# A change to a kernel

A Trainium2 kernel in raw Bass. Each change is traced through the code before it is run; then its result is given, and at the end why.

## The inputs

From the reference program:

~~~python
kernel_name = 'mk_gnn_resnorm_d2_gnn_r8_8c7efd'
~~~

The reference program's inputs, by name, type and shape:

~~~text
x: float32 [6250, 160]
src: int32 [200000]
dst: int32 [200000]
edge_attr_4: float32 [200000, 4]
edge_attr_8: float32 [200000, 8]
node_vec1: float32 [6250, 1]
L0_gnn_W_sc_s: float32 [64, 64]
L0_gnn_W_sc_v: float32 [32, 32]
L0_gnn_W1_s: float32 [64, 64]
L0_gnn_W1_v: float32 [32, 32]
L0_gnn_W2_s: float32 [96, 64]
L0_gnn_W2_v: float32 [96, 32]
L0_gnn_W3: float32 [96, 1]
L0_gnn_fcW1: float32 [8, 64]
L0_gnn_fcW2: float32 [64, 192]
L1_gnn_W1: float32 [64, 64]
L1_gnn_W2: float32 [32, 64]
L1_gnn_W3: float32 [64, 32]
L1_gnn_W4: float32 [32, 32]
L1_gnn_W5: float32 [32, 32]
L1_gnn_Ws: float32 [64, 64]
L1_gnn_Wv: float32 [32, 32]
~~~

## The kernel

This version passes the check below. Parts that the changes do not touch are left out, as marked.

~~~python
from contextlib import ExitStack
import numpy as np
import concourse.bass as bass
from concourse import mybir
ALU = mybir.AluOpType
ACT = mybir.ActivationFunctionType
F32 = mybir.dt.float32
I32 = mybir.dt.int32
AX = mybir.AxisListType
P = 128
NODES, EDGES = 6250, 200000
MUL0, MUL1 = 64, 32
D = MUL0 + 3 * MUL1
NY = 4
RAD, HID = 8, 64
WNUM = 2 * MUL0 + 2 * MUL1
CH = 7
CHUNK = CH * P
NCH = -(-EDGES // CHUNK)
RING = 4
assert NCH % RING == 0
TILES = NCH * CH
EPAD = TILES * P
WIN = P // NY
FRONT = (CH + 1) // 2
SPAN = FRONT * P
G = 7
NT = -(-NODES // P)
NG = NT // G
assert NG * G == NT
LOOPS = NCH // RING
ROW = NY * D
BLOCKS = ROW // P
PIECE = 512
TOTAL_ROWS = (LOOPS - 1) * PIECE
BATCH = 5
EARLY, LATE = 2, (LOOPS - 1) // BATCH - 2
EARLY_NODES = EARLY * BATCH * PIECE // NY
assert TOTAL_ROWS >= (NODES + WIN) * NY
PROD = 2 * D
OUTS = (1 + D, D)
INV3, INV6 = 1 / np.sqrt(3.0), 1 / np.sqrt(6.0)
MIX = 1 / np.sqrt(MUL0 + MUL1)
C1 = np.sqrt(3.0 / (MUL0 + 2 * MUL1))
LIN_S, LIN_V = 1 / np.sqrt(MUL0), 1 / np.sqrt(MUL1)
NEIGHBORS = 10.0
EPS = 1e-5
TURN = 2 * np.pi
TURN_HI = 6.28125
TURN_MID = float(np.float32(TURN - TURN_HI))
TURN_LO = float(TURN - TURN_HI - TURN_MID)
ROUND = 1.5 * 2.0**23
PI_IN = 3.1415925
def load_and_embed(nc, io, keep):
    with ExitStack() as ctx:
        def sb(name, shape, dt=F32):
            return ctx.enter_context(nc.sbuf_tensor(name, shape, dt))
        def sem(name):
            return ctx.enter_context(nc.semaphore(name))
        xt_a = sb("xt_a", [P, 2, G * P])
        xt_b = sb("xt_b", [MUL1, 2, G * P])
        embed_a = sb("embed_a", [P, 2, P])
        embed_b = sb("embed_b", [MUL1, 2, MUL1])
        map0_scale = sb("map0_scale", [P, BLOCKS, 1])
        dst_int = sb("dst_int", [P, TILES], I32)
        dst_chunks = sb("dst_chunks", [NCH // 2, 2, CHUNK], I32)
        range_rows = sb("range_rows", [NCH // 2, 2, 2], I32)
        least = sb("least", [P, 2, 2 * LOOPS])
        banks = ctx.enter_context(nc.psum_tensor("embed_banks", [P, G, 512], F32))
        embed_in = sem("embed_in")
        embed_scaled = sem("embed_scaled")
        weights_in = sem("weights_in")
        attr_in = sem("attr_in")
        xt_in = [sem("xt_in_even"), sem("xt_in_odd")]
        embedded = sem("embedded")
        rows_out = sem("rows_out")
        self_out = sem("self_out")
        rows_stored = sem("rows_stored")
        zeros_made = sem("zeros_made")
        chunks_in = sem("chunks_in")
        ranges_made = sem("ranges_made")
        ranges_stored = sem("ranges_stored")
        ranges_in = sem("ranges_in")
        dst_in = sem("dst_in")
        src_in = sem("src_in")
        y_in = sem("y_in")
        block = ctx.enter_context(nc.Block())
        def over_groups(eng, step):
            with eng.Fori(0, NG // 2) as i:
                for h in range(2):
                    step(i * 2 + h, i, h)
            step(NG - 1, NG // 2, 0)
        weights = (("map0", keep["map0"]), ("map0_scale", map0_scale), ("fc1", keep["fc1"]), ("fc2", keep["fc2"]),
                   ("node_of_column", keep["node_of_column"]), ("identity", keep["identity"]),
                   ("harmonic_mask", keep["harmonic_mask"]))
        @block.sync
        def _(sp):
            def load_columns(g, h):
                cols = bass.ds(g * (G * P), G * P)
                sp.dma_start(xt_a[:, h, :], io["x_t"][0:P, cols]).then_inc(xt_in[h], 16)
                sp.dma_start(xt_b[:, h, :], io["x_t"][P:D, cols]).then_inc(xt_in[h], 16)
            def store_rows(g):
                sp.wait_ge(rows_out, g * G + G)
                sp.dma_start(keep["src_table"].rearrange("(t p) f -> p t f", p=P)[:, bass.ds(g * G, G), :],
                             keep["rows"][:, bass.ds(g * G, G), :]).then_inc(rows_stored, 16)
            sp.dma_start(embed_a[:], io["embed_a"]).then_inc(embed_in, 16)
            sp.dma_start(embed_b[:], io["embed_b"]).then_inc(embed_in, 16)
            load_columns(0, 0)
            sp.dma_start(keep["attr"][:], io["attr"]).then_inc(attr_in, 16)
            load_columns(1, 1)
            for name, place in weights:
                sp.dma_start(place[:], io[name]).then_inc(weights_in, 16)
            with sp.Fori(0, (NG - 3) // 2) as i:
                for h in range(2):
                    g = i * 2 + h
                    sp.wait_ge(embedded, g * G + G)
                    load_columns(g + 2, h)
                    store_rows(g)
            sp.wait_ge(embedded, (NG - 2) * G)
            load_columns(NG - 1, 0)
            for g in (NG - 3, NG - 2, NG - 1):
                store_rows(g)
            sp.wait_ge(rows_stored, 16 * NG)
        @block.tensor
        def _(pe):
            pe.wait_ge(embed_scaled, 2)
            def embed_group(g, i, h):
                pe.wait_ge(xt_in[h], i * 32 + 32)
                for t in range(G):
                    pe.wait_ge(self_out, g * G + (t + 1))
                    out = banks[:, t, 0:2 * D].rearrange("p (a f) -> p a f", a=2)
                    cols = slice(t * P, t * P + P)
                    pe.matmul(out[:, :, 0:P], xt_a[:, h, cols], embed_a[:], start=True, stop=True)
                    pe.matmul(out[:, :, P:], xt_b[:, h, cols], embed_b[:], start=True, stop=True).then_inc(embedded, 1)
            over_groups(pe, embed_group)
        @block.scalar
        def _(act):
            def clear(k):
                rows = keep["total0"][k * (BATCH * PIECE):(k + 1) * (BATCH * PIECE), :]
                act.dma_start(rows.rearrange("(k p r) f -> p k (r f)", p=P, r=PIECE // P),
                              keep["zeros"][:].unsqueeze(1).broadcast_to([P, BATCH, PIECE // P * D])
                              ).then_inc(keep["early_zeros"], 16)
            act.wait_ge(zeros_made, 1)
            act.wait_ge(xt_in[1], 32)
            clear(0)
            act.wait_ge(attr_in, 16)
            with act.Fori(0, NG) as g:
                for t in range(G):
                    n = g * G + t
                    act.wait_ge(embedded, n + 1)
                    nc.scalar.activation(keep["rows"][:, bass.ds(n, 1), :].rearrange("p t f -> p (t f)"),
                                         banks[:, t, 0:D], ACT.Copy, scale=keep["attr"][:, bass.ds(n, 1)]
                                         ).then_inc(rows_out, 1)
            for k in range(1, EARLY):
                clear(k)
        @block.vector
        def _(dve):
            nc.vector.memset(keep["zeros"][:], 0.0).then_inc(zeros_made, 1)
            nc.vector.memset(least[:], float(NODES))
            dve.sem_inc(self_out, G)
            dve.wait_ge(embed_in, 32)
            nc.vector.tensor_scalar(embed_a[0:MUL0], embed_a[0:MUL0], float(LIN_S), None, ALU.mult)
            nc.vector.tensor_scalar(embed_a[MUL0:], embed_a[MUL0:], float(LIN_V), None,
                                    ALU.mult).then_inc(embed_scaled, 1)
            nc.vector.tensor_scalar(embed_b[:], embed_b[:], float(LIN_V), None, ALU.mult).then_inc(embed_scaled, 1)
            dve.wait_ge(chunks_in, 16)
            nc.vector.tensor_reduce(range_rows[:, :, 0], dst_chunks[:], AX.X, ALU.min)
            nc.vector.tensor_reduce(range_rows[:, :, 1], dst_chunks[:], AX.X, ALU.max).then_inc(ranges_made, 1)
            dve.wait_ge(attr_in, 16)
            def take_self(groups):
                with dve.Fori(*groups) as g:
                    for t in range(G):
                        n = g * G + t
                        dve.wait_ge(rows_out, n + 1)
                        nc.vector.tensor_scalar(keep["sc"][:, bass.ds(n, 1), :].rearrange("p t f -> p (t f)"),
                                                banks[:, t, D:2 * D], keep["attr"][:, bass.ds(n, 1)], None,
                                                ALU.mult).then_inc(self_out, 1)
            take_self((0, 3))
            dve.wait_ge(ranges_in, 16)
            nc.vector.tensor_copy(keep["first_node"][:], keep["ranges"][:].rearrange("p (c r) -> p c r", r=2)[:, :, 0])
            dve.drain()
            nc.vector.tensor_reduce(least[:, 0, 0:LOOPS], keep["first_node"][:].rearrange("p (l r) -> p l r", r=RING),
                                    AX.X, ALU.min)
            reach, at = 1, 0
            while reach < LOOPS:
                dve.drain()
                nc.vector.tensor_tensor(least[:, 1 - at, 0:LOOPS], least[:, at, 0:LOOPS],
                                        least[:, at, reach:reach + LOOPS], ALU.min)
                reach, at = 2 * reach, 1 - at
            for first, then in ((1 / P, -(P - 1) / (2 * P)), (1.0, ROUND), (1.0, -ROUND)):
                dve.drain()
                nc.vector.tensor_scalar(least[:, at, 0:LOOPS], least[:, at, 0:LOOPS], first, then, ALU.mult, ALU.add)
            dve.drain()
            nc.vector.tensor_copy(keep["ready"][:], least[:, at, 0:LOOPS])
            take_self((3, 5))
            dve.wait_ge(dst_in, 16)
            nc.vector.tensor_copy(keep["dst"][:], dst_int[:])
            dve.wait_ge(weights_in, 16 * len(weights))
            nc.vector.tensor_scalar(keep["fc2"][:], keep["fc2"][:], float(1 / np.sqrt(HID)), None, ALU.mult)
            nc.vector.tensor_tensor(keep["map0"][:], keep["map0"][:],
                                    map0_scale[:].broadcast_to([P, BLOCKS, OUTS[0]]), ALU.mult)
            dve.drain()
            nc.vector.tensor_scalar(keep["map0"][:, :, 0:1], keep["map0"][:, :, 0:1], 0.1, None, ALU.mult)
            take_self((5, NG))
        @block.gpsimd
        def _(pool):
            pool.dma_start(dst_chunks[:], io["dst_chunks"]).then_inc(chunks_in, 16)
            pool.dma_start(keep["src"][:], io["src"]).then_inc(src_in, 16)
            pool.dma_start(dst_int[:], io["dst"]).then_inc(dst_in, 16)
            pool.wait_ge(ranges_made, 1)
            pool.dma_start(keep["range_table"].rearrange("a (p q) -> (a p) q", q=4),
                           range_rows[:].rearrange("p a b -> p (a b)")).then_inc(ranges_stored, 16)
            pool.wait_ge(ranges_stored, 16)
            pool.dma_start(keep["ranges"][:], keep["range_table"].broadcast_to([P, 2 * NCH])).then_inc(ranges_in, 16)
            for part in range(2):
                pool.wait_ge(embedded, (part + 2) * G)
                half = slice(part * (TILES // 2), (part + 1) * (TILES // 2))
                pool.dma_start(keep["y"][:, half, :], io["y"][:, half, :]).then_inc(y_in, 16)
            pool.wait_ge(src_in, 16)
            pool.wait_ge(dst_in, 16)
            pool.wait_ge(ranges_in, 16)
            pool.wait_ge(y_in, 32)
def sum_over_edges(nc, io, keep, layer, result=None):
    weighted = layer == 0
    table = keep["src_table"] if weighted else keep["x1_table"]
    total = keep["total0"] if weighted else keep["total1"]
    width = PROD if weighted else D
    with ExitStack() as ctx:
        def sb(name, shape, dt=F32):
            return ctx.enter_context(nc.sbuf_tensor(f"{name}{layer}", shape, dt))
        def sem(name):
            return ctx.enter_context(nc.semaphore(f"{name}{layer}"))
        def psum(name, shape):
            return ctx.enter_context(nc.psum_tensor(f"{name}{layer}", shape, F32))
# ... lines 235 to 243 left out
        moments = sb("moments", [P, 2])
        norm = sb("norm", [P, 4])
        window = psum("window", [P, 512])
        turn_bank = psum("turn_bank", [P, 512])
# ... lines 248 to 282 left out
        zeros_in_loop = sem("zeros_in_loop")
        next_zeros = sem("next_zeros")
# ... lines 285 to 289 left out
        NB = len(banks_of)
        def node_counter(eng, name):
            counter = eng.alloc_register(f"{name}{layer}")
            eng.reg_mov(counter, 0)
            return counter
        def tile_of(eng, counter):
            return eng.snap(counter, min_val=0, max_val=NT - 1)
        def if_ready(eng, i, counter, work):
            ready = eng.value_load(keep["ready"][0:1, bass.ds(i, 1)])
            tile = tile_of(eng, counter)
            with eng.If(ready > tile):
                work(tile)
                eng.reg_add(counter, counter, 1)
        def if_begun(eng, begun, counter, work):
            first, tile = eng.snap(begun), tile_of(eng, counter)
            with eng.If(first > tile):
                work(tile)
                eng.reg_add(counter, counter, 1)
        def over_rest(eng, counter, *works):
            with eng.Fori(tile_of(eng, counter), NT) as tile:
                for work in works:
                    work(tile)
        def over_chunks(eng, step):
            with eng.Fori(0, NCH // RING - 1) as i:
                for h in range(RING):
                    step(i * RING + h, i, h)
            for h in range(RING):
                step(NCH - RING + h, NCH // RING - 1, h)
        def is_last(c, ahead):
            return isinstance(c, int) and c + ahead >= NCH
        def lap(i, h, ring):
            return i * (RING // ring) + (h // ring + 1)
        def bounds(eng, c, addressed=False):
            known = dict(min_val=0, max_val=NODES - 1) if addressed else {}
            lo = eng.value_load(keep["ranges"][0:1, bass.ds(c * 2, 1)], **known)
            hi = eng.value_load(keep["ranges"][0:1, bass.ds(c * 2 + 1, 1)], **known)
            return lo, hi
        def stage_indices(copy, c, h):
            copy(indices[:, h, :], keep["src"][:, bass.ds(c * CH, CH)]).then_inc(indices_ready, 1)
        @block.gpsimd
        def _(pool):
            def gather(c, h):
                pool.wait_ge(indices_ready, c + 1)
                pool.sem_inc(gathers_begun, 1)
                for k in range(CH):
                    pool.indirect_dma_start(
                        gathered[:, h, k, :], None, table,
                        bass.IndirectOffsetOnAxis(indices[:, h, k:k + 1], axis=0),
                    ).then_inc(rows_in[h], 16)
            for c in range(RING):
                gather(c, c)
            def gather_ahead(c, i, h):
                if is_last(c, RING):
                    return
                if weighted:
                    pool.wait_ge(w_used, (c + 1) * NB)
                else:
                    pool.wait_ge(chunk_begun, c + 2)
                gather(c + RING, h)
            over_chunks(pool, gather_ahead)
        @block.sync
        def _(sp):
            passes = sp.alloc_register(f"sp_passes{layer}")
            sp.reg_mov(passes, 0)
            if weighted:
                sp.wait_ge(keep["early_zeros"], 16 * EARLY)
            sp.dma_start(slab[:], total[0:P, :]).then_inc(slab_stored, 16)
            begun = node_counter(sp, "sp_begun")
            def load_node(tile):
                n = sp.snap(passes)
                sp.wait_ge(slab_stored, n * 16 + 16)
                sp.sem_inc(totals_complete, 1)
                sp.wait_ge(transposed, tile + 1)
                sp.dma_start(sums[:], total[0:NT * P * NY, :].rearrange("(t p d) f -> t p (d f)", p=P, d=NY)[
                    bass.ds(tile, 1)].rearrange("t p f -> p (t f)")).then_inc(sums_in, 16)
            def add_windows(c, early=False):
                lo, hi = bounds(sp, c, addressed=True)
                if early:
                    with sp.If(hi >= EARLY_NODES - WIN):
                        sp.wait_ge(zeros_in_loop, 16 * LATE)
                        sp.sem_inc(late_rows_seen, 1)
                with sp.Fori(lo, hi + 1, WIN) as base:
                    n = sp.snap(passes)
                    rows = total[bass.ds(base * NY, P), :]
                    sp.wait_ge(slab_stored, n * 16 + 16)
                    sp.dma_start(slab[:], rows).then_inc(slab_in, 16)
                    sp.wait_ge(window_added, n + 2)
                    sp.dma_start(rows, slab[:]).then_inc(slab_stored, 16)
                    sp.reg_add(passes, passes, 1)
            def loop_step(i, early=False):
                if_ready(sp, i, begun, load_node)
                for h in range(RING):
                    add_windows(i * RING + h, early)
            if weighted:
                with sp.Fori(0, LATE) as i:
                    loop_step(i, early=True)
                sp.wait_ge(zeros_in_loop, 16 * LATE)
            with sp.Fori(LATE if weighted else 0, LOOPS) as i:
                loop_step(i)
            over_rest(sp, begun, load_node)
            n = sp.snap(passes)
            sp.wait_ge(slab_stored, n * 16 + 16)
            sp.sem_inc(all_stored, 1)
        @block.tensor
        def _(pe):
            def make_hidden(c, i, h):
                pe.wait_ge(radial_in[h % 2], lap(i, h, 2) * 32)
                if not (isinstance(c, int) and c == 0):
                    pe.wait_ge(hid_active, c)
                pe.matmul(hid_bank[:, 0:SPAN], keep["fc1"][:], radial[:, h % 2, :],
                          start=True, stop=True).then_inc(hid_ready, 1)
            def make_weights(c):
                pe.wait_ge(hid_active, c + 1)
                for banks, tiles in (((0, 1), (0, 4, 1, 5)), ((2, 3), (6, 2, 3))):
                    if not (isinstance(c, int) and c == 0):
                        pe.wait_ge(w_used, (c - 1) * NB + (banks[1] + 1))
                    for k in tiles:
                        b = next(b for b in banks if k in banks_of[b])
                        j = banks_of[b].index(k)
                        part = slice(0, HID) if k < FRONT else slice(HID, 2 * HID)
                        at = k % FRONT * P
                        mm = pe.matmul(w_banks[:, b, j * WNUM:(j + 1) * WNUM], hidden[part, at:at + P],
                                       keep["fc2"][part, :], start=True, stop=True)
                        if k == banks_of[b][-1]:
                            mm.then_inc(w_ready, 1)
            passes = pe.alloc_register(f"pe_passes{layer}")
            pe.reg_mov(passes, 0)
            def sum_windows(c, i, h):
                if not weighted:
                    pe.wait_ge(rows_in[h], lap(i, h, RING) * (16 * CH))
                lo, hi = bounds(pe, c)
                with pe.Fori(lo, hi + 1, WIN):
                    n = pe.snap(passes)
                    pe.wait_ge(window_added, n + 1)
                    for k in range(CH):
                        if k in (0, 2):
                            pe.wait_ge(spread_ready, n * 2 + (1 if k == 0 else 2))
                        mm = pe.matmul(window[:, 0:width], spread[:, k, :],
                                       product[:, h % 2, k, :] if weighted else gathered[:, h, k, :],
                                       start=(k == 0), stop=(k == CH - 1))
                    mm.then_inc(window_ready, 1)
                    pe.reg_add(passes, passes, 1)
            def turn_node(tile):
                pe.wait_ge(sums_in, tile * 16 + 16)
                pe.wait_ge(results_out, tile + 1)
                for k in range(BLOCKS):
                    out = turn_bank[:, k * P:(k + 1) * P] if k < BLOCKS - 1 else map_bank[:, 0:P]
                    mm = pe.transpose(out, sums[:, k * P:(k + 1) * P], keep["identity"][:])
                mm.then_inc(transposed, 1)
            def map_node(tile):
                pe.wait_ge(turned_out, tile + 1)
                for k in range(BLOCKS):
                    mm = pe.matmul(results, turned[:, k * P:(k + 1) * P], node_map[:, k, :],
                                   start=(k == 0), stop=(k == BLOCKS - 1))
                mm.then_inc(mapped, 1)
            begun, done = node_counter(pe, "pe_begun"), node_counter(pe, "pe_done")
            pe.sem_inc(transposed, 1)
            if weighted:
                make_hidden(0, 0, 0)
                make_weights(0)
                make_hidden(1, 0, 1)
            def step(c, i, h):
                if weighted and not is_last(c, 1):
                    make_weights(c + 1)
                if weighted and not is_last(c, 2):
                    make_hidden(c + 2, i, h + 2)
                sum_windows(c, i, h)
                if h == 1:
                    if_ready(pe, i, begun, turn_node)
                if h == 2:
                    if_begun(pe, begun, done, map_node)
# ... lines 461 to 463 left out
        def _(act):
            def turn_out(tile):
                act.wait_ge(transposed, tile + 2)
                nc.scalar.copy(turned[:, 0:512], turn_bank[:])
                nc.scalar.copy(turned[:, 512:], map_bank[:, 0:P]).then_inc(turned_out, 1)
            def take_results(tile):
                act.wait_ge(mapped, tile + 1)
                if weighted:
                    nc.scalar.copy(keep["rows"][:, bass.ds(tile, 1), :].rearrange("p t f -> p (t f)"), results[:, 1:])
                    nc.scalar.copy(keep["angle"][:, bass.ds(tile, 1)], results[:, 0:1]).then_inc(results_out, 1)
                else:
                    act.wait_ge(relus_used, tile + 1)
                    nc.scalar.activation(relus[:], results, ACT.Relu).then_inc(results_out, 1)
            begun, done = node_counter(act, "act_begun"), node_counter(act, "act_done")
            act.sem_inc(results_out, 1)
            if not weighted:
                closed = node_counter(act, "act_closed")
                def close_node(tile):
                    act.wait_ge(var_ready, tile + 1)
                    nc.scalar.activation(norm[:, 1:2], norm[:, 0:1], ACT.Sqrt).then_inc(std_ready, 1)
                    act.wait_ge(normed, tile + 1)
                    act.dma_start(result.rearrange("(t p) f -> p t f", p=P)[:, bass.ds(tile, 1), :],
                                  keep["rows"][:, bass.ds(tile, 1), :]).then_inc(result_stored, 16)
                for c in range(RING):
                    stage_indices(nc.scalar.copy, c, c)
# ... lines 489 to 499 left out
                over_rest(act, begun, turn_out, take_results, close_node)
                act.wait_ge(result_stored, 16 * NT)
                return
            def load_radial(c, h):
                for rows, at, n in ((slice(0, RAD), 0, SPAN), (slice(RAD, 2 * RAD), SPAN, CHUNK - SPAN)):
                    act.dma_start(radial[rows, h % 2, 0:n],
                                  io["radial_t"][:, bass.ds(c * CHUNK + at, n)]).then_inc(radial_in[h % 2], 16)
            act.wait_ge(pad_cleared, 1)
            load_radial(0, 0)
            load_radial(1, 1)
            def activate(c, i, h):
                if not (isinstance(c, int) and c == 0):
                    act.wait_ge(w_ready, c * NB)
                act.wait_ge(hid_ready, c + 1)
                nc.scalar.activation(hidden[:], hid_bank[:, 0:SPAN], ACT.Silu,
                                     scale=float(1 / np.sqrt(RAD))).then_inc(hid_active, 1)
                if not is_last(c, 2):
                    load_radial(c + 2, h)
            def clear(table, at, pieces):
                return act.dma_start(
                    table[bass.ds(at, pieces * PIECE), :].rearrange("(k p r) f -> p k (r f)", p=P, r=PIECE // P),
                    keep["zeros"][:].unsqueeze(1).broadcast_to([P, pieces, PIECE // P * D]))
            def loop_step(i, late=False):
                for h in range(1, RING + 1):
                    activate(i * RING + h, i, h)
                    if h == 1:
                        clear(keep["total1"], i * PIECE, 1).then_inc(next_zeros, 16)
                        if late:
                            clear(total, (i + EARLY) * (BATCH * PIECE), BATCH).then_inc(zeros_in_loop, 16)
                    if h == 3:
                        if_ready(act, i, begun, turn_out)
                    if h == 4:
                        if_begun(act, begun, done, take_results)
            activate(0, 0, 0)
            with act.Fori(0, LATE) as i:
                loop_step(i, late=True)
            with act.Fori(LATE, LOOPS - 1) as i:
                loop_step(i)
            for h in range(1, RING):
# ... lines 539 to 541 left out
            over_rest(act, begun, turn_out, take_results)
            act.wait_ge(next_zeros, 16 * (LOOPS - 1))
        @block.vector
        def _(dve):
            passes = dve.alloc_register(f"dve_passes{layer}")
            dve.reg_mov(passes, 0)
            def weigh(c, i, h):
                slot, half = h % RING, h % 2
                dve.wait_ge(rows_in[slot], lap(i, h, RING) * (16 * CH))
                if not is_last(c, RING):
                    stage_indices(nc.vector.tensor_copy, c + RING, slot)
                for b, tiles in enumerate(banks_of):
                    m, pair = len(tiles), slice(tiles[0], tiles[-1] + 1)
                    dve.wait_ge(w_ready, c * NB + b + 1)
                    w = w_banks[:, b, 0:m * WNUM].rearrange("p (t w) -> p t w", t=m)
                    nc.vector.tensor_tensor(
                        product[:, half, pair, :].rearrange("p t (a f) -> p t a f", a=2)[:, :, :, 0:MUL0],
                        w[:, :, 0:2 * MUL0].rearrange("p t (a f) -> p t a f", a=2),
                        gathered[:, slot, pair, 0:MUL0].unsqueeze(2).broadcast_to([P, m, 2, MUL0]), ALU.mult)
                    for j, k in enumerate(tiles):
                        last = nc.vector.tensor_tensor(
                            product[:, half, k, :].rearrange("p (a f) -> p a f", a=2)[:, :, MUL0:D].rearrange(
                                "p a (c u) -> p a c u", c=3),
                            w[:, j, 2 * MUL0:].rearrange("p (a u) -> p a u", a=2).unsqueeze(2).broadcast_to(
                                [P, 2, 3, MUL1]),
                            gathered[:, slot, k, MUL0:D].rearrange("p (c u) -> p c u", c=3).unsqueeze(1).broadcast_to(
                                [P, 2, 3, MUL1]), ALU.mult)
                    last.then_inc(w_used, 1)
            def make_spread(c):
                dve.drain()
                for k in range(CH):
                    ins = nc.vector.scalar_tensor_tensor(
                        spread[:, k, :].rearrange("p (n d) -> p n d", d=NY),
                        keep["node_of_column"][:].rearrange("p (n d) -> p n d", d=NY),
                        offset[:, k:k + 1],
                        keep["y"][:, bass.ds(c * CH + k, 1), :].broadcast_to([P, WIN, NY]),
                        ALU.is_equal, ALU.mult)
                    if k in (1, CH - 1):
                        ins.then_inc(spread_ready, 1)
            def add_window(n):
                dve.wait_ge(slab_in, n * 16 + 16)
                dve.wait_ge(window_ready, n + 1)
                if not weighted:
                    nc.vector.tensor_tensor(slab[:], window[:, 0:D], slab[:], ALU.add).then_inc(window_added, 1)
                else:
                    nc.vector.scalar_tensor_tensor(slab[:], window[:, 0:D], keep["harmonic_mask"][:, 0:1],
                                                   slab[:], ALU.mult, ALU.add)
                    dve.drain()
                    nc.vector.scalar_tensor_tensor(slab[:], window[:, D:PROD], keep["harmonic_mask"][:, 1:2],
                                                   slab[:], ALU.mult, ALU.add).then_inc(window_added, 1)
                dve.reg_add(passes, passes, 1)
            def sum_windows(c, between):
                lo, hi = bounds(dve, c)
                nc.vector.tensor_scalar(offset[:], keep["dst"][:, bass.ds(c * CH, CH)],
                                        keep["first_node"][:, bass.ds(c, 1)], None,
                                        ALU.subtract).then_inc(chunk_begun, 1)
                n = dve.snap(passes)
                make_spread(c)
                between()
                add_window(n)
                with dve.If(hi - lo >= WIN):
                    with dve.Fori(lo + WIN, hi + 1, WIN):
                        n = dve.snap(passes)
                        nc.vector.tensor_scalar(offset[:], offset[:], float(-WIN), None, ALU.add)
                        make_spread(c)
                        add_window(n)
            dve.sem_inc(window_added, 1)
            if weighted:
                nc.vector.memset(radial[:, :, CHUNK - SPAN:], 0.0)
                dve.drain().then_inc(pad_cleared, 1)
                for c in range(RING):
                    stage_indices(nc.vector.tensor_copy, c, c)
                weigh(0, 0, 0)
            def normalise_node(tile):
                row = keep["rows"][:, bass.ds(tile, 1), :].rearrange("p t f -> p (t f)")
                dve.wait_ge(results_out, tile + 2)
                nc.vector.scalar_tensor_tensor(row, row, 2.0, relus[:], ALU.mult, ALU.add).then_inc(relus_used, 1)
# ... lines 619 to 622 left out
                dve.drain()
                nc.vector.tensor_scalar(norm[:, 0:1], moments[:, 1:2], EPS, None, ALU.add).then_inc(var_ready, 1)
                dve.wait_ge(std_ready, tile + 1)
                nc.vector.reciprocal(norm[:, 2:3], norm[:, 1:2])
                dve.drain()
                nc.vector.scalar_tensor_tensor(norm[:, 3:4], moments[:, 0:1], -1.0, norm[:, 2:3], ALU.mult, ALU.mult)
                dve.drain()
                nc.vector.tensor_scalar(row, row, norm[:, 2:3], norm[:, 3:4], ALU.mult, ALU.add).then_inc(normed, 1)
            def step(c, i, h):
                if weighted and not is_last(c, 1):
                    sum_windows(c, lambda: weigh(c + 1, i, h + 1))
                else:
                    sum_windows(c, lambda: None)
                if not weighted and h == 3:
                    if_ready(dve, i, begun, normalise_node)
# ... lines 638 to 643 left out
def close_layer_0(nc, io, keep):
    with ExitStack() as ctx:
        def sb(name, shape, dt=F32):
            return ctx.enter_context(nc.sbuf_tensor(name, shape, dt))
        def sem(name):
            return ctx.enter_context(nc.semaphore(name))
# ... lines 650 to 659 left out
        norm = sb("row_norm", [P, 4, NT])
# ... lines 661 to 665 left out
        mix_banks = ctx.enter_context(nc.psum_tensor("mix_banks", [P, 2, 512], F32))
# ... lines 667 to 672 left out
        weighted = sem("rows_weighted")
# ... lines 674 to 679 left out
        def row(place, n):
            return place[:, bass.ds(n, 1), :].rearrange("p t f -> p (t f)")
        def rows_of(place, g):
            return place[:, bass.ds(g * G, G), :].rearrange("p t f -> p (t f)")
        @block.sync
        def _(sp):
            for at, n in ((0, G), (G, 2 * G), (3 * G, 4 * G)):
                sp.dma_start(x[:, at:at + n, :], io["x"][:, at:at + n, :]).then_inc(x_in, 16)
            for place, name in ((mid_s, "mid_s"), (mid_v, "mid_v"), (end_s, "end_s"), (end_v, "end_v"),
                                (map1_scale, "map1_scale")):
                sp.dma_start(place[:], io[name]).then_inc(mids_in, 16)
            with sp.Fori(0, NG) as g:
                sp.wait_ge(normed, g + 1)
                sp.dma_start(keep["x1_table"].rearrange("(t p) f -> p t f", p=P)[:, bass.ds(g * G, G), :],
                             keep["rows"][:, bass.ds(g * G, G), :]).then_inc(x1_stored, 16)
            sp.wait_ge(x1_stored, 16 * NG)
        @block.tensor
        def _(pe):
            pe.wait_ge(mids_in, 16 * 5)
            for k in range(BLOCKS):
                cols = slice(k * P, (k + 1) * P)
                pe.matmul(mix_banks[:, 0, k * MUL0:(k + 1) * MUL0], mid_s[:, cols], end_s[:], start=True, stop=True)
                for c in range(3):
                    at = (k * 3 + c) * MUL1
                    mm = pe.matmul(mix_banks[:, 1, at:at + MUL1], mid_v[:, c, cols], end_v[:], start=True, stop=True)
            mm.then_inc(mixed, 1)
        @block.scalar
        def _(act):
            act.wait_ge(angles_ready, 1)
            nc.scalar.activation(sines[:], angles[:], ACT.Sin).then_inc(sines_ready, 1)
            act.wait_ge(scaled_ready, 1)
            def weigh(g):
                for place, factor in ((keep["rows"], sine_attr[:, :]), (keep["sc"], sines[:, 1, :])):
                    for t in range(G):
                        n = g * G + t
                        ins = nc.scalar.activation(row(place, n), row(place, n), ACT.Copy,
                                                   scale=factor[:, bass.ds(n, 1)])
                    ins.then_inc(weighted, 1)
            def root(g):
                act.wait_ge(var_ready, g + 1)
                at = bass.ds(g * G, G)
                nc.scalar.activation(norm[:, 1, at], norm[:, 0, at], ACT.Sqrt).then_inc(std_ready, 1)
            def normalise(g):
                act.wait_ge(shift_ready, g + 1)
                for t in range(G):
                    n = g * G + t
                    ins = nc.scalar.activation(row(keep["rows"], n), row(keep["rows"], n), ACT.Identity,
                                               bias=norm[:, 3, bass.ds(n, 1)], scale=norm[:, 2, bass.ds(n, 1)])
                ins.then_inc(normed, 1)
            weigh(0)
            with act.Fori(0, NG - 1) as g:
                weigh(g + 1)
                root(g)
                normalise(g)
            root(NG - 1)
            normalise(NG - 1)
        @block.vector
        def _(dve):
            vv = nc.vector
            vv.tensor_tensor(ang[:], keep["angle"][:], keep["attr"][:], ALU.mult)
            dve.drain()
            vv.tensor_scalar(turns[:], ang[:], float(1 / TURN), ROUND, ALU.mult, ALU.add)
            dve.drain()
            vv.tensor_scalar(turns[:], turns[:], -ROUND, None, ALU.add)
            for part in (TURN_HI, TURN_MID, TURN_LO):
                dve.drain()
                vv.scalar_tensor_tensor(ang[:], turns[:], -part, ang[:], ALU.mult, ALU.add)
            dve.drain()
            vv.tensor_scalar(below[:], ang[:], float(np.pi / 2), float(-TURN), ALU.is_gt, ALU.mult)
            vv.tensor_scalar(angles[:, 1, :], ang[:], float(np.pi / 2), None, ALU.add)
            vv.tensor_scalar(angles[:, 0, :], ang[:], PI_IN, -PI_IN, ALU.min, ALU.max)
            dve.drain()
            vv.tensor_tensor(angles[:, 1, :], angles[:, 1, :], below[:], ALU.add)
            dve.drain()
            vv.tensor_scalar(angles[:, 1, :], angles[:, 1, :], PI_IN, -PI_IN, ALU.min,
                             ALU.max).then_inc(angles_ready, 1)
            dve.wait_ge(sines_ready, 1)
            vv.tensor_tensor(sine_attr[:], sines[:, 0, :], keep["attr"][:], ALU.mult).then_inc(scaled_ready, 1)
            dve.wait_ge(x_in, 16 * 3)
            def add(g):
                dve.wait_ge(weighted, g * 2 + 1)
                vv.tensor_tensor(rows_of(keep["rows"], g), rows_of(keep["rows"], g), rows_of(x, g), ALU.add)
                dve.drain()
                dve.wait_ge(weighted, g * 2 + 2)
                vv.tensor_tensor(rows_of(keep["rows"], g), rows_of(keep["rows"], g), rows_of(keep["sc"], g), ALU.add)
            def take_stats(g):
                dve.drain()
                for t in range(G):
                    vv.bn_stats(stats6[:, t, :], row(keep["rows"], g * G + t))
                dve.drain()
                for t in range(G):
                    vv.bn_aggr(stats2[:, t, :], stats6[:, t, :])
                dve.drain()
                at = bass.ds(g * G, G)
                vv.tensor_copy(stats[:, at, :], stats2[:])
                vv.tensor_scalar(norm[:, 0, at], stats2[:, :, 1], EPS, None, ALU.add).then_inc(var_ready, 1)
            def make_shift(g):
                at = bass.ds(g * G, G)
                dve.wait_ge(std_ready, g + 1)
                vv.reciprocal(norm[:, 2, at], norm[:, 1, at])
                dve.drain()
                vv.scalar_tensor_tensor(norm[:, 3, at], stats[:, at, 0], -1.0, norm[:, 2, at],
                                        ALU.mult, ALU.mult).then_inc(shift_ready, 1)
            add(0)
            take_stats(0)
            with dve.Fori(0, NG - 1) as g:
                add(g + 1)
                make_shift(g)
                take_stats(g + 1)
            dve.wait_ge(mixed, 1)
            vv.tensor_tensor(keep["map1"][:, :, 0:MUL0],
                             mix_banks[:, 0, 0:BLOCKS * MUL0].rearrange("p (k f) -> p k f", k=BLOCKS),
                             map1_scale[:, :, 0:1].broadcast_to([P, BLOCKS, MUL0]), ALU.mult)
            vv.tensor_tensor(keep["map1"][:, :, MUL0:].rearrange("p k (c u) -> p k c u", c=3),
                             mix_banks[:, 1, 0:BLOCKS * 3 * MUL1].rearrange("p (k c u) -> p k c u", k=BLOCKS, c=3),
                             map1_scale[:, :, 1:].unsqueeze(3).broadcast_to([P, BLOCKS, 3, MUL1]), ALU.mult)
            make_shift(NG - 1)
def build(nc, io, out):
    with ExitStack() as ctx:
        def sb(name, shape, dt=F32):
            return ctx.enter_context(nc.sbuf_tensor(name, shape, dt))
        keep = {
            "rows": sb("rows", [P, NT, D]),
            "sc": sb("self_rows", [P, NT, D]),
            "angle": sb("angle", [P, NT]),
            "attr": sb("node_attr", [P, NT]),
            "src": sb("edge_src", [P, TILES + CH], I32),
            "dst": sb("edge_dst", [P, TILES]),
# ... lines 808 to 810 left out
            "ready": sb("ready", [P, LOOPS], I32),
            "fc1": sb("fc1", [2 * RAD, 2 * HID]),
            "fc2": sb("fc2", [2 * HID, WNUM]),
            "map0": sb("map0", [P, BLOCKS, OUTS[0]]),
            "map1": sb("map1", [P, BLOCKS, OUTS[1]]),
            "node_of_column": sb("node_of_column", [P, P]),
            "identity": sb("identity", [P, P]),
            "harmonic_mask": sb("harmonic_mask", [P, 2]),
            "zeros": sb("zeros", [P, PIECE // P * D]),
            "early_zeros": ctx.enter_context(nc.semaphore("early_zeros")),
            "src_table": nc.dram_tensor("src_table", (NT * P, D), F32, kind="Internal").ap(),
            "x1_table": nc.dram_tensor("x1_table", (NT * P, D), F32, kind="Internal").ap(),
            "total0": nc.dram_tensor("total0", (TOTAL_ROWS, D), F32, kind="Internal").ap(),
            "total1": nc.dram_tensor("total1", (TOTAL_ROWS, D), F32, kind="Internal").ap(),
            "range_table": nc.dram_tensor("range_table", (1, 2 * NCH), I32, kind="Internal").ap(),
        }
        load_and_embed(nc, io, keep)
        sum_over_edges(nc, io, keep, 0)
        close_layer_0(nc, io, keep)
        sum_over_edges(nc, io, keep, 1, out)
def kernel(**inputs):
    import numpy as np
    import concourse.bacc as bacc
    from concourse.bass_utils import run_bass_kernel_spmd
    f = {name: np.asarray(a) for name, a in inputs.items()}
    def by_node(a):
        full = np.zeros((NT * P, a.shape[1]), a.dtype)
        full[:NODES] = a
        return np.ascontiguousarray(full.reshape(NT, P, -1).transpose(1, 0, 2))
    def by_edge(a, fill=0):
        full = np.full((EPAD, a.shape[1]), fill, a.dtype)
        full[:EDGES] = a
        return full
    def in_tiles(a):
        return np.ascontiguousarray(a.reshape(TILES, P, -1).transpose(1, 0, 2))
    def by_component(a):
        v = a[:, MUL0:].reshape(len(a), MUL1, 3).transpose(0, 2, 1)
        return np.concatenate([a[:, :MUL0], v.reshape(len(a), 3 * MUL1)], axis=1)
    def scalars(d):
        return slice(d * D, d * D + MUL0)
    def vectors(d, c):
        at = d * D + MUL0 + c * MUL1
        return slice(at, at + MUL1)
    def in_blocks(a):
        return np.ascontiguousarray(a.reshape(BLOCKS, P, -1).transpose(1, 0, 2))
# ... lines 856 to 914 left out
    io = {name: nc.dram_tensor(f"in_{name}", a.shape, mybir.dt.from_np(a.dtype), kind="ExternalInput").ap()
          for name, a in arrays.items()}
    out = nc.dram_tensor("out_rows", (NT * P, D), F32, kind="ExternalOutput").ap()
    build(nc, io, out)
    run = run_bass_kernel_spmd(nc, [{f"in_{name}": a for name, a in arrays.items()}], core_ids=[0])
    rows = run.results[0]["out_rows"][:NODES]
# ... lines 921 to 923 left out
~~~

## The check

Each version is built for the chip and then run in the instruction-level simulator with its race detector on. The run must end, and the outputs must be finite and agree with the reference within bounds. A version can fail by a data race, a semaphore race, a deadlock, NaN or inf, wrong values, a read of memory that it has not written, or a refusal by the build. The simulator fills memory that was never written with NaN and refuses most reads of bytes that still belong to an earlier tile.

## Change 1, to the kernel above

~~~diff
--- before.py
+++ after.py
@@ -27,7 +27,8 @@
 G = 7
 NT = -(-NODES // P)
 NG = NT // G
-assert NG * G == NT
+XT_RING = 3
+assert NG * G == NT and NG % XT_RING == 1
 LOOPS = NCH // RING
 ROW = NY * D
 BLOCKS = ROW // P
@@ -57,13 +58,14 @@
             return ctx.enter_context(nc.sbuf_tensor(name, shape, dt))
         def sem(name):
             return ctx.enter_context(nc.semaphore(name))
-        xt_a = sb("xt_a", [P, 2, G * P])
-        xt_b = sb("xt_b", [MUL1, 2, G * P])
+        xt_a = sb("xt_a", [P, XT_RING, G * P])
+        xt_b = sb("xt_b", [MUL1, XT_RING, G * P])
         embed_a = sb("embed_a", [P, 2, P])
         embed_b = sb("embed_b", [MUL1, 2, MUL1])
         map0_scale = sb("map0_scale", [P, BLOCKS, 1])
         dst_int = sb("dst_int", [P, TILES], I32)
         dst_chunks = sb("dst_chunks", [NCH // 2, 2, CHUNK], I32)
+        warm = sb("warm", [P, 1])
         range_rows = sb("range_rows", [NCH // 2, 2, 2], I32)
         least = sb("least", [P, 2, 2 * LOOPS])
         banks = ctx.enter_context(nc.psum_tensor("embed_banks", [P, G, 512], F32))
@@ -71,7 +73,7 @@
         embed_scaled = sem("embed_scaled")
         weights_in = sem("weights_in")
         attr_in = sem("attr_in")
-        xt_in = [sem("xt_in_even"), sem("xt_in_odd")]
+        xt_in = [sem(f"xt_in_slot{h}_") for h in range(XT_RING)]
         embedded = sem("embedded")
         rows_out = sem("rows_out")
         self_out = sem("self_out")
@@ -83,44 +85,38 @@
         ranges_in = sem("ranges_in")
         dst_in = sem("dst_in")
         src_in = sem("src_in")
-        y_in = sem("y_in")
         block = ctx.enter_context(nc.Block())
-        def over_groups(eng, step):
-            with eng.Fori(0, NG // 2) as i:
-                for h in range(2):
-                    step(i * 2 + h, i, h)
-            step(NG - 1, NG // 2, 0)
         weights = (("map0", keep["map0"]), ("map0_scale", map0_scale), ("fc1", keep["fc1"]), ("fc2", keep["fc2"]),
                    ("node_of_column", keep["node_of_column"]), ("identity", keep["identity"]),
                    ("harmonic_mask", keep["harmonic_mask"]))
         @block.sync
         def _(sp):
-            def load_columns(g, h):
-                cols = bass.ds(g * (G * P), G * P)
+            def load_columns(g):
+                h, cols = g % XT_RING, slice(g * (G * P), (g + 1) * (G * P))
                 sp.dma_start(xt_a[:, h, :], io["x_t"][0:P, cols]).then_inc(xt_in[h], 16)
                 sp.dma_start(xt_b[:, h, :], io["x_t"][P:D, cols]).then_inc(xt_in[h], 16)
-            def store_rows(g):
-                sp.wait_ge(rows_out, g * G + G)
-                sp.dma_start(keep["src_table"].rearrange("(t p) f -> p t f", p=P)[:, bass.ds(g * G, G), :],
-                             keep["rows"][:, bass.ds(g * G, G), :]).then_inc(rows_stored, 16)
+            def clear(k):
+                rows = keep["total0"][k * (BATCH * PIECE):(k + 1) * (BATCH * PIECE), :]
+                sp.dma_start(rows.rearrange("(k p r) f -> p k (r f)", p=P, r=PIECE // P),
+                             keep["zeros"][:].unsqueeze(1).broadcast_to([P, BATCH, PIECE // P * D])
+                             ).then_inc(keep["early_zeros"], 16)
             sp.dma_start(embed_a[:], io["embed_a"]).then_inc(embed_in, 16)
             sp.dma_start(embed_b[:], io["embed_b"]).then_inc(embed_in, 16)
-            load_columns(0, 0)
+            load_columns(0)
             sp.dma_start(keep["attr"][:], io["attr"]).then_inc(attr_in, 16)
-            load_columns(1, 1)
+            load_columns(1)
+            load_columns(2)
             for name, place in weights:
                 sp.dma_start(place[:], io[name]).then_inc(weights_in, 16)
-            with sp.Fori(0, (NG - 3) // 2) as i:
-                for h in range(2):
-                    g = i * 2 + h
-                    sp.wait_ge(embedded, g * G + G)
-                    load_columns(g + 2, h)
-                    store_rows(g)
-            sp.wait_ge(embedded, (NG - 2) * G)
-            load_columns(NG - 1, 0)
-            for g in (NG - 3, NG - 2, NG - 1):
-                store_rows(g)
-            sp.wait_ge(rows_stored, 16 * NG)
+            for g in range(XT_RING, NG):
+                sp.wait_ge(embedded, (g - XT_RING + 1) * G)
+                load_columns(g)
+            sp.wait_ge(zeros_made, 1)
+            clear(0)
+            sp.wait_ge(embedded, NT)
+            sp.wait_ge(rows_stored, 16 * (NG - 1))
+            for k in range(1, EARLY):
+                clear(k)
         @block.tensor
         def _(pe):
             pe.wait_ge(embed_scaled, 2)
@@ -132,17 +128,14 @@
                     cols = slice(t * P, t * P + P)
                     pe.matmul(out[:, :, 0:P], xt_a[:, h, cols], embed_a[:], start=True, stop=True)
                     pe.matmul(out[:, :, P:], xt_b[:, h, cols], embed_b[:], start=True, stop=True).then_inc(embedded, 1)
-            over_groups(pe, embed_group)
+            with pe.Fori(0, NG // XT_RING) as i:
+                for h in range(XT_RING):
+                    embed_group(i * XT_RING + h, i, h)
+            embed_group(NG - 1, NG // XT_RING, 0)
         @block.scalar
         def _(act):
-            def clear(k):
-                rows = keep["total0"][k * (BATCH * PIECE):(k + 1) * (BATCH * PIECE), :]
-                act.dma_start(rows.rearrange("(k p r) f -> p k (r f)", p=P, r=PIECE // P),
-                              keep["zeros"][:].unsqueeze(1).broadcast_to([P, BATCH, PIECE // P * D])
-                              ).then_inc(keep["early_zeros"], 16)
             act.wait_ge(zeros_made, 1)
-            act.wait_ge(xt_in[1], 32)
-            clear(0)
+            nc.scalar.activation(warm[:], keep["zeros"][:, 0:1], ACT.Copy)
             act.wait_ge(attr_in, 16)
             with act.Fori(0, NG) as g:
                 for t in range(G):
@@ -151,8 +144,10 @@
                     nc.scalar.activation(keep["rows"][:, bass.ds(n, 1), :].rearrange("p t f -> p (t f)"),
                                          banks[:, t, 0:D], ACT.Copy, scale=keep["attr"][:, bass.ds(n, 1)]
                                          ).then_inc(rows_out, 1)
-            for k in range(1, EARLY):
-                clear(k)
+                act.wait_ge(rows_out, g * G + G)
+                act.dma_start(keep["src_table"].rearrange("(t p) f -> p t f", p=P)[:, bass.ds(g * G, G), :],
+                              keep["rows"][:, bass.ds(g * G, G), :]).then_inc(rows_stored, 16)
+            act.wait_ge(rows_stored, 16 * NG)
         @block.vector
         def _(dve):
             nc.vector.memset(keep["zeros"][:], 0.0).then_inc(zeros_made, 1)
@@ -213,13 +208,12 @@
             pool.wait_ge(ranges_stored, 16)
             pool.dma_start(keep["ranges"][:], keep["range_table"].broadcast_to([P, 2 * NCH])).then_inc(ranges_in, 16)
             for part in range(2):
-                pool.wait_ge(embedded, (part + 2) * G)
+                pool.wait_ge(embedded, (3, NG)[part] * G)
                 half = slice(part * (TILES // 2), (part + 1) * (TILES // 2))
-                pool.dma_start(keep["y"][:, half, :], io["y"][:, half, :]).then_inc(y_in, 16)
+                pool.dma_start(keep["y"][:, half, :], io["y"][:, half, :]).then_inc(keep["y_in"], 16)
             pool.wait_ge(src_in, 16)
             pool.wait_ge(dst_in, 16)
             pool.wait_ge(ranges_in, 16)
-            pool.wait_ge(y_in, 32)
 def sum_over_edges(nc, io, keep, layer, result=None):
     weighted = layer == 0
     table = keep["src_table"] if weighted else keep["x1_table"]
@@ -366,7 +360,7 @@
                 lo, hi = bounds(sp, c, addressed=True)
                 if early:
                     with sp.If(hi >= EARLY_NODES - WIN):
-                        sp.wait_ge(zeros_in_loop, 16 * LATE)
+                        sp.wait_ge(zeros_in_loop, 16 * BATCH * LATE)
                         sp.sem_inc(late_rows_seen, 1)
                 with sp.Fori(lo, hi + 1, WIN) as base:
                     n = sp.snap(passes)
@@ -383,7 +377,7 @@
             if weighted:
                 with sp.Fori(0, LATE) as i:
                     loop_step(i, early=True)
-                sp.wait_ge(zeros_in_loop, 16 * LATE)
+                sp.wait_ge(zeros_in_loop, 16 * BATCH * LATE)
             with sp.Fori(LATE if weighted else 0, LOOPS) as i:
                 loop_step(i)
             over_rest(sp, begun, load_node)
@@ -515,17 +509,17 @@
                                      scale=float(1 / np.sqrt(RAD))).then_inc(hid_active, 1)
                 if not is_last(c, 2):
                     load_radial(c + 2, h)
-            def clear(table, at, pieces):
-                return act.dma_start(
-                    table[bass.ds(at, pieces * PIECE), :].rearrange("(k p r) f -> p k (r f)", p=P, r=PIECE // P),
-                    keep["zeros"][:].unsqueeze(1).broadcast_to([P, pieces, PIECE // P * D]))
+            def clear(table, at):
+                return act.dma_start(table[bass.ds(at, PIECE), :].rearrange("(p r) f -> p (r f)", p=P),
+                                     keep["zeros"][:])
             def loop_step(i, late=False):
                 for h in range(1, RING + 1):
                     activate(i * RING + h, i, h)
-                    if h == 1:
-                        clear(keep["total1"], i * PIECE, 1).then_inc(next_zeros, 16)
-                        if late:
-                            clear(total, (i + EARLY) * (BATCH * PIECE), BATCH).then_inc(zeros_in_loop, 16)
+                    if h == 2:
+                        clear(keep["total1"], i * PIECE).then_inc(next_zeros, 16)
+                    if late:
+                        for k in (0, 1) if h == 1 else (h,):
+                            clear(total, (i * BATCH + (EARLY * BATCH + k)) * PIECE).then_inc(zeros_in_loop, 16)
                     if h == 3:
                         if_ready(act, i, begun, turn_out)
                     if h == 4:
@@ -591,13 +585,13 @@
                                                    slab[:], ALU.mult, ALU.add).then_inc(window_added, 1)
                 dve.reg_add(passes, passes, 1)
             def sum_windows(c, between):
-                lo, hi = bounds(dve, c)
                 nc.vector.tensor_scalar(offset[:], keep["dst"][:, bass.ds(c * CH, CH)],
                                         keep["first_node"][:, bass.ds(c, 1)], None,
                                         ALU.subtract).then_inc(chunk_begun, 1)
                 n = dve.snap(passes)
                 make_spread(c)
                 between()
+                lo, hi = bounds(dve, c)
                 add_window(n)
                 with dve.If(hi - lo >= WIN):
                     with dve.Fori(lo + WIN, hi + 1, WIN):
@@ -605,6 +599,8 @@
                         nc.vector.tensor_scalar(offset[:], offset[:], float(-WIN), None, ALU.add)
                         make_spread(c)
                         add_window(n)
+            if weighted:
+                dve.wait_ge(keep["y_in"], 32)
             dve.sem_inc(window_added, 1)
             if weighted:
                 nc.vector.memset(radial[:, :, CHUNK - SPAN:], 0.0)
@@ -707,6 +703,7 @@
         def _(act):
             act.wait_ge(angles_ready, 1)
             nc.scalar.activation(sines[:], angles[:], ACT.Sin).then_inc(sines_ready, 1)
+            nc.scalar.activation(norm[:, 1, 0:1], keep["zeros"][:, 0:1], ACT.Sqrt)
             act.wait_ge(scaled_ready, 1)
             def weigh(g):
                 for place, factor in ((keep["rows"], sine_attr[:, :]), (keep["sc"], sines[:, 1, :])):
@@ -817,6 +814,7 @@
             "identity": sb("identity", [P, P]),
             "harmonic_mask": sb("harmonic_mask", [P, 2]),
             "zeros": sb("zeros", [P, PIECE // P * D]),
+            "y_in": ctx.enter_context(nc.semaphore("y_in")),
             "early_zeros": ctx.enter_context(nc.semaphore("early_zeros")),
             "src_table": nc.dram_tensor("src_table", (NT * P, D), F32, kind="Internal").ap(),
             "x1_table": nc.dram_tensor("x1_table", (NT * P, D), F32, kind="Internal").ap(),
~~~

### Trace

1. Hunks in order.
- Constants: `XT_RING = 3`, with an assert on `NG % XT_RING`.
- Buffers: `xt_a` and `xt_b` get three slots; `warm` [P,1] is new.
- Semaphores: `xt_in` has three entries; `y_in` moves to `keep`.
- Sync block: loads for g = 0..6 are unrolled, `clear` moves here, the row stores leave, and a wait on `rows_stored` at `16 * (NG - 1)` appears.
- Tensor block: ring of three.
- Scalar block: a warm Copy, the row stores, and the final wait on `rows_stored`.
- Pool block: `y` loads wait for 3*G and NG*G, and `wait_ge(y_in, 32)` is gone.
- Edge phase: `zeros_in_loop` thresholds are multiplied by BATCH, and clears go one piece at a time at h = 1..4.
- Vector: `bounds` moves after `between()`, and a `y_in` wait is added for layer 0.
- close_layer_0: a dummy Sqrt into `norm[:, 1, 0:1]`.

2. Constants. NT = 49, NG = 7, and 7 % 3 = 1, so the assert holds. NCH = 224, LOOPS = 56, EARLY = 2, LATE = 55//5 - 2 = 9, TOTAL_ROWS = 55*512 = 28160.

3. Space. Each xt buffer goes from 7168 to 10752 bytes per partition, about 7 KiB of growth in all. The printed `keep` tiles plus a `y` of 25088 bytes come to roughly 115 KB, and this phase adds about 37 KB. That is far below the roughly 208 KiB usable.

4. Column ring. Groups 0, 1, 2 fill slots 0, 1, 2. For g = 3, sync waits `embedded >= 7`, so group 0 has been read, then fills slot 0. For g = 6 it waits 28, so group 3 has been read, and fills slot 0 again. PE waits `xt_in[h]` at `i * 32 + 32`: group 0 needs 32, group 3 needs 64, group 6 (i = 2, h = 0) needs 96. A slot's next pair of DMAs is issued only after PE has passed the wait for the previous pair, so each threshold equals all increments that can exist by then. Both the data and the counts are ordered.

5. Row stores on the scalar queue. After seven activations, `act.wait_ge(rows_out, g * G + G)` holds the DMA until their completion. g = 0 needs 7, g = 3 needs 28, g = 6 needs 49. `act.wait_ge(rows_stored, 16 * NG)` = 112 ends the stream and covers `src_table` before layer 0 gathers. Scalar waits on nothing that sync issues after its own `rows_stored` wait, so no cycle forms.

6. Which increments can meet sync's new wait? The lines are `sp.wait_ge(embedded, NT)` and then `sp.wait_ge(rows_stored, 16 * (NG - 1))`, a threshold of 96. The seven stores share one semaphore at 16 each, 112 in total. Scalar issues store 5 after `rows_out >= 42` and store 6 after `rows_out >= 49`, and between them no line waits for store 5 to complete. `embedded >= 49` only says the matmuls are done; it does not keep store 6 back. So store 6 can be in flight, or issued, while sync still waits for 96.

7. Does sharing one issuing queue order those increments? The Trainium skill's DMA page says completion is not FIFO per issuing engine, and that DMAs in flight on one semaphore can fill each other's count before the earlier one has landed. 96 can thus be made of stores 0..5, or of stores 0..4 with part of 5 and part of 6. Different increments can meet the wait. The data behind it is harmless: sync goes on to `clear(1)`, which reads `keep["zeros"]` and writes `total0`, neither of which the stores touch. It is a race on the semaphore, not on bytes.

8. Do the kernel's other waits take this form? `xt_in`, `radial_in` and `rows_in` are split by slot, and `weights_in`, `early_zeros`, `next_zeros` and `x1_stored` are waited at full totals. The old `rows_stored` wait was also the total. The 96 of 112 stands alone among the printed lines.

9. `zeros_made`, `early_zeros`. Sync waits `zeros_made` before `clear(0)`, so `zeros` is written. Two clears give 32, which layer 0's `16 * EARLY` awaits. Rows 0..5119 are covered.

10. Late clears. h = 1 issues k = 0 and 1; h = 2, 3, 4 issue k = 2, 3, 4: five per trip and 45 over nine. The threshold 16*5*9 = 720 is the total. Start rows: i = 0, k = 0 gives 5120; i = 4, k = 2 gives 32*512 = 16384; i = 8, k = 4 gives 54*512 = 27648, ending at 28160, the table's end. Both sides hold 640 floats per partition.

11. Could the later last clear stall sync's unconditional wait after its loop? That clear follows `activate(36)`, which needs `w_ready` of chunk 35 and `hid_ready >= 37`; PE issues both in step 34 ahead of its window sum. Sync has by then served chunks through 35 and node loads through i = 8, so scalar's turn at h = 3 can also proceed. The conditional early wait depends on `hi >= 1248`. If edges are ordered by destination at about 28 nodes per chunk, chunk 35 ends near 1008. The input preparation is left out, so this part cannot be fully settled.

12. `total1` clears at h = 2 still run for i = 0..54, 55 increments against `16 * (LOOPS - 1)`.

13. `y`. Both loads total 32, and vector waits 32 before any layer 0 `make_spread`, the only printed reader. The destination lives in `keep`, so crossing the block end touches no released tile. Pool's `embedded >= 49` depends only on PE, vector and scalar progress, and `ranges_in` was issued ahead of it, so vector is not starved.

14. Moved `bounds`. `n` is snapped before `between()`, `weigh` does not change `passes`, and `ranges` is constant. `lo` and `hi` are loaded before their first use in the `If`.

15. Dummy activations. `warm` reads `zeros` after `zeros_made` and nobody reads it. The Sqrt of 0 writes 0 to `norm[:, 1, 0:1]`; `root(0)` overwrites it on the same FIFO engine after `var_ready`, which follows later `weighted` increments from that engine. Vector reads only after `std_ready`. No NaN arises.

16. Weighing. Ring, clears, `y` and dummy activations hold in the printed lines. The one fault is sync's `rows_stored` wait at 96 while a seventh DMA on the same semaphore may be outstanding. It is met in the first phase, ahead of any layer work, and no line orders store 6 after that wait. The forecast is a semaphore race report; the remaining doubt is whether the detector credits same-queue DMAs with an order.

Verdict before the run: it fails with a semaphore race (chance of passing: 27 in 100).

### Result

The version failed with a semaphore race.

~~~text
SemaphoreRace: Activation (I-356) increments semaphore 112:rows_stored from 96 to 112 and is not ordered after SP (I-84)'s wait for it >= 96, which can be met by Activation (I-356) (incremented it to 16), Activation (I-356) (incremented it to 32), Activation (I-356) (incremented it to 48), Activation (I-356) (incremented it to 64), Activation (I-356) (incremented it to 80), Activation (I-356) (incremented it to 96) and also by Activation (I-356) (incremented it to 32), Activation (I-356) (incremented it to 48), Activation (I-356) (incremented it to 64), Activation (I-356) (incremented it to 80), Activation (I-356) (incremented it to 96) and this update: on hardware the wait may pass after either.
~~~

## Why change 1 failed

Another version passed the same check. Against the failing version:

~~~diff
--- before.py
+++ after.py
@@ -113,8 +113,7 @@
                 load_columns(g)
             sp.wait_ge(zeros_made, 1)
             clear(0)
-            sp.wait_ge(embedded, NT)
-            sp.wait_ge(rows_stored, 16 * (NG - 1))
+            sp.wait_ge(rows_stored, 16 * NG)
             for k in range(1, EARLY):
                 clear(k)
         @block.tensor
@@ -208,7 +207,10 @@
             pool.wait_ge(ranges_stored, 16)
             pool.dma_start(keep["ranges"][:], keep["range_table"].broadcast_to([P, 2 * NCH])).then_inc(ranges_in, 16)
             for part in range(2):
-                pool.wait_ge(embedded, (3, NG)[part] * G)
+                if part == 0:
+                    pool.wait_ge(embedded, 3 * G)
+                else:
+                    pool.wait_ge(rows_stored, 16 * NG)
                 half = slice(part * (TILES // 2), (part + 1) * (TILES // 2))
                 pool.dma_start(keep["y"][:, half, :], io["y"][:, half, :]).then_inc(keep["y_in"], 16)
             pool.wait_ge(src_in, 16)
~~~

Scalar's loop issues seven `src_table` stores, each `.then_inc(rows_stored, 16)`, for a total of 112. Inside the loop it waits on `embedded` and `rows_out`, never for the previous store. Sync waits `rows_stored >= 16 * (NG - 1)` = 96. `sp.wait_ge(embedded, NT)` holds back no store. The seventh store can therefore be in flight during the wait. The message lists two sets that meet 96: the first six updates, or the second to sixth (those that brought it to 32 through 96) together with the update from 96 to 112.

The deciding rule, that such a wait may pass after either, is in the message. The DMA page supports it: completion is not FIFO per issuing engine, and two DMAs in flight on one semaphore can fill each other's count.

The repair waits `16 * NG` = 112, which only all seven stores can reach, so it cures the race. Pool's second `y` load now waits on the same semaphore, also at the full 112. Dropping the `embedded` wait costs nothing, because the last store already needs `rows_out >= 49`. In the old kernel, sync waited `rows_stored` only at the full total.

By the code, a chip's data would likely be unharmed (not run). What follows the wait, `clear(1)`, reads `keep["zeros"]` and writes `total0`, neither touched by a store, and scalar still waits for all 112. Only the checker objects here.

The trace in hindsight. Steps 6 and 7 decided it: threshold 96, total 112, no line holding back the seventh store, and no FIFO completion on one queue. That matches the message. Step 7 also rightly found the bytes behind the wait harmless.

One sentence is inexact: step 13 says that `embedded >= 49` depends only on PE, vector and scalar progress, but PE also needs sync's column loads. Those loads wait only on `embedded`, so the step's conclusion stands. Recounted: ring waits 32, 64, 96; clears 45 and 720; last row 28160; space about 115 KB plus 37 KB.

The result settles step 16's doubt: the detector gives same-queue DMA increments no order. Step 11 rested in part on left-out input preparation. The failing run does not settle it, but the passing version keeps those clear lines and passes in the simulator. No second fault was named.

To carry over. When a change adds a wait on a DMA semaphore below its final total, check that each later increment on it is ordered after the wait or after the increments that the wait counts. Sharing one issuing queue does not order the completions.
